# A change to a kernel

A Trainium2 kernel in raw Bass. Each change is traced through the code before it is run; then its result is given, and at the end why.

## The inputs

The reference program's inputs, by name, type and shape:

~~~text
x: float32 [16, 100, 512]
ctx_2048: float32 [16, 361, 512]
mask_1xSxS2_ff0: float32 [1, 100, 361]
L0_attn_w_q: float32 [512, 512]
L0_attn_w_k: float32 [512, 512]
L0_attn_w_v: float32 [512, 512]
L0_attn_w_o: float32 [512, 512]
L0_xattn_Wq: float32 [512, 2048]
L0_xattn_bq: float32 [2048]
L0_xattn_Wk: float32 [512, 512]
L0_xattn_bk: float32 [512]
L0_xattn_Wv: float32 [512, 512]
L0_xattn_bv: float32 [512]
L0_xattn_Wo: float32 [2048, 512]
L0_xattn_qn_w: float32 [128]
L0_xattn_kn_w: float32 [128]
L0_ffn_router_w: float32 [512, 8]
L0_ffn_router_b: float32 [8]
L0_ffn_expert_w: float32 [8, 512, 512]
L0_ffn_expert_b: float32 [8, 512]
L0_ffn_proj_w: float32 [512, 512]
L0_ffn_proj_b: float32 [512]
L0_ffn_norm_w: float32 [512]
~~~

## The kernel

This version passes the check below. Parts that the changes do not touch are left out, as marked.

~~~python
from collections import namedtuple
from contextlib import ExitStack
import concourse.bass as bass
from concourse import mybir
F32 = mybir.dt.float32
F32R = mybir.dt.float32r
U32 = mybir.dt.uint32
BF16 = mybir.dt.bfloat16
I32 = mybir.dt.int32
ALU = mybir.AluOpType
ACT = mybir.ActivationFunctionType
AX = mybir.AxisListType
P = 128
B, S, D = 16, 100, 512
DC = D // P
# ... lines 16 to 18 left out
SH, SHD = 16, 32
SR = P // SHD
# ... lines 21 to 65 left out
def self_attention_phase(nc, sem, head, ctxT, bk, x_nat, xT, w_q, w_k, w_v, w_o, Wq, bq, qn_w, kn_w, causal, ident, ident_s, x1_d, q_d):
    with ExitStack() as ctx:
# ... lines 68 to 77 left out
        carry = sb("a_carry", [S, SR + 1])
# ... lines 79 to 88 left out
        probs = sb("a_probs", [S, SR, DC, S])
        nmax = sb("a_nmax", [S, SH])
        psums = sb("a_psums", [S, SR, DC])
        rinv = sb("a_rinv", [S, SR, DC])
        pT = sb("a_pT", [S, SR, DC, S])
# ... lines 94 to 104 left out
        bank = head.bank
        s_bank = bank[0:SR]
# ... lines 107 to 114 left out
        xT_in, x_in, xT_hi, xT_lo = sem("xT_in"), sem("x_in"), sem("xT_hi"), sem("xT_lo")
# ... lines 116 to 118 left out
        pt_done, pt_ev, v_done, v_ev = sem("pt_done"), sem("pt_ev"), sem("v_done"), sem("v_ev")
# ... lines 120 to 137 left out
        def has_next(pair):
            return not (isinstance(pair, int) and pair >= B // 2 - 1)
        block = ctx.enter_context(nc.Block())
        @block.sync
        def _(sp):
# ... lines 143 to 154 left out
            def body(i, par, pair):
                is_int = isinstance(i, int)
                back, front = not (is_int and i == 0), not (is_int and i == B)
                if par == 0 and has_next(pair):
# ... lines 159 to 194 left out
        def _(pe):
# ... lines 196 to 202 left out
                        mm = pe.matmul(bank[m // 2 if is_q else 2 + m // 2][:, m % 2 * 2 * S:(m % 2 + 1) * 2 * S],
                                       lhsT=w[:, c, m * P:(m + 1) * P], rhs=xTr[:, c, :], start=c == 0, stop=c == DC - 1)
                    if m % 2:
                        mm.then_inc(qs_done if is_q else ks_done, 1)
            def project_next(pair, par, ms):
                if par == 0:
                    project(pair + 1, wk_s, ms, wk_in)
                else:
                    project(pair + 1, wq_s, ms, wq_in)
            def transpose_q(i, n):
                pe.wait_ge(q_rdy, 4 * (i - 1) + n + 1)
                if n < 2:
                    pe.wait_ge(q_ev, 4 * (i - 1) + 3 + n)
                else:
                    pe.wait_ge(qT_lo, 4 * (i - 1) + n - 1)
                for h in range(XG):
                    mm = pe.transpose(bank[4 + n % 2][:, h * S:(h + 1) * S],
                                      qn[:, n, h * XHD:(h + 1) * XHD], ident_s[0:S, 0:S])
                mm.then_inc(qT_done, 1)
            def context_keys(c):
                pe.wait_ge(head.ctx_lo, c + 1)
                if c == 0:
                    keep_busy(pe, first_key_bank(bank, c)[:, 0:P], ident_s, 12)
                pe.wait_ge(head.w_lo, 2)
                product3(pe, first_key_bank(bank, c)[0:KT, :], lambda i: head.ctxh[:, c, i, :], lambda i: head.ctxl[:, c, i, :],
                         lambda i: head.Wkh[:, i, :], lambda i: head.Wkl[:, i, :], range(DC)).then_inc(head.k_done, 1)
            project(0, wk_s, range(DC), wk_in)
            project(0, wq_s, range(DC), wq_in)
            pe.wait_ge(consts, 48)
            def body(i, par, pair):
                is_int = isinstance(i, int)
                back, front = not (is_int and i == 0), not (is_int and i == B)
                if front:
                    pe.wait_ge(qs_ev, 2 * (pair + 1))
                    pe.wait_ge(ks_ev, pair + 1)
                    if par == 1 and has_next(pair):
                        pe.wait_ge(kn_ev, 2 * (pair + 2))
                    cols = slice(par * S, (par + 1) * S)
                    for c in range(DC):
                        for r in range(SR):
                            mm = pe.matmul(s_bank[r][0:S, c * S:(c + 1) * S], lhsT=qTs[r * SHD:(r + 1) * SHD, c, cols],
                                           rhs=kTs[r * SHD:(r + 1) * SHD, c, cols], start=True, stop=True)
                            if c == DC - 1:
                                mm.then_inc(sc_done, 1)
                if front:
                    pe.wait_ge(xT_lo, pair + 1)
                    if is_int and i == 0:
                        keep_busy(pe, bank[6][:, 0:P], ident_s, 8)
                        pe.wait_ge(w_lo, 1)
                    product3(pe, bank[7][0:S, :], lambda c: xTh[:, c, cols], lambda c: xTl[:, c, cols],
                             lambda c: wvh[:, c, :], lambda c: wvl[:, c, :], range(2), last=False)
                if is_int and i == B:
                    context_keys(0)
                if back:
                    wait(pe, x1_rdy, i)
                    for c in range(DC):
                        mm = pe.transpose(bank[6][:, c * S:(c + 1) * S], x1_s[:, c * P:(c + 1) * P], ident_s[0:S, 0:S])
                    mm.then_inc(x1T_done, 1)
                if front:
                    product3(pe, bank[7][0:S, :], lambda c: xTh[:, c, cols], lambda c: xTl[:, c, cols],
                             lambda c: wvh[:, c, :], lambda c: wvl[:, c, :], range(2, DC),
                             first=False).then_inc(v_done, 1)
                if back:
                    wait(pe, x1T_lo, i)
                    for n in range(4):
                        if n >= 2:
                            wait(pe, q_ev, 4 * (i - 1) + n - 1)
                        if is_int and i == 1:
                            pe.wait_ge(w_lo, 3 + n)
                        product3(pe, bank[4 + n % 2][0:S, :], lambda c: x1Th[:, c, :], lambda c: x1Tl[:, c, :],
                                 lambda c: Wqh[:, n, c, :], lambda c: Wql[:, n, c, :], range(DC)).then_inc(qx_done, 1)
                if front:
                    for r in range(SR):
                        if is_int and i == 0:
                            keep_busy(pe, bank[6][:, 0:P], ident_s, 4 if r else 8)
                        pe.wait_ge(pn_rdy, 4 * i + r + 1)
                        for c in range(DC):
                            mm = pe.transpose(s_bank[r][0:S, c * S:(c + 1) * S], probs[:, r, c, :], ident_s[0:S, 0:S])
                        mm.then_inc(pt_done, 1)
                if back:
# ... lines 283 to 298 stand in the diff
                    transpose_q(i, 2)
                    transpose_q(i, 3)
                if is_int and i == B:
                    context_keys(2)
                if front:
                    if has_next(pair):
                        project_next(pair, par, range(1, DC))
                    pe.wait_ge(oT_lo, i + 1)
                    if is_int and i == 0:
                        pe.wait_ge(w_lo, 2)
                    product3(pe, bank[6][0:S, :], lambda c: oTh[:, c, :], lambda c: oTl[:, c, :],
                             lambda c: woh[:, c, :], lambda c: wol[:, c, :], range(DC)).then_inc(y_done, 1)
            over_batches(pe, body)
        @block.scalar
        def _(act):
            def split_hi(n):
                act.wait_ge(w_raw[n % 2], 16 * (n // 2 + 1))
                act.activation(pieces[n][1], stage[:, n % 2], ACT.Copy).then_inc(w_hi, 1)
            def context_weights_hi(n):
                act.wait_ge(head.w_raw[n % 2], 16 * (n // 2 + 1))
                act.activation(head.pieces[n][2], head.pieces[n][1], ACT.Copy).then_inc(head.w_hi, 1)
            def scaled_q(pair, half):
                act.wait_ge(qs_done, 2 * pair + half + 1)
                act.activation(qTs[:, 2 * half:2 * half + 2].rearrange("p c t -> p (c t)"), bank[half][:, 0:4 * S], ACT.Copy,
                               scale=float(SHD) ** -0.5).then_inc(qs_ev, 1)
            def split_xT(pair):
                act.wait_ge(xT_in, 16 * (pair + 1))
                act.activation(xTh[:], xTr[:], ACT.Copy).then_inc(xT_hi, 1)
            def queries_hi(i, n):
                act.wait_ge(qT_done, 4 * (i - 1) + n + 1)
                if not (isinstance(i, int) and i == B and n >= 2):
                    wait(act, q_out[n % 2], 16 * (2 * (i - 1) + n // 2))
                act.activation(q_slot(i, n)[:, 0, :], bank[4 + n % 2][:, 0:XG * S], ACT.Copy,
                               scale=qkw_s[:, 3:4]).then_inc(qT_hi, 1)
            split_xT(0)
            scaled_q(0, 0)
            scaled_q(0, 1)
            split_hi(0)
            split_hi(1)
            def body(i, par, pair):
                is_int = isinstance(i, int)
                back, front = not (is_int and i == 0), not (is_int and i == B)
                if back:
                    wait(act, x1T_done, i)
                    act.activation(x1Th[:].rearrange("p c t -> p (c t)"), bank[6][:, 0:DC * S],
                                   ACT.Copy).then_inc(x1T_hi, 1)
                if is_int and i == B:
                    context_weights_hi(2)
                    context_weights_hi(3)
                if front:
                    for r in range(SR):
                        act.wait_ge(t_rdy, 4 * i + r + 1)
                        for c in range(DC):
                            h = r * DC + c
                            e = act.activation(probs[:, r, c, :], probs[:, r, c, :], ACT.Exp, scale=-1.0,
                                               bias=nmax[:, h:h + 1], accum_out=psums[:, r, c:c + 1])
                        e.then_inc(p_rdy, 1)
                    if is_int and i == 1:
                        split_hi(5)
                    act.wait_ge(v_done, i + 1)
                    act.activation(v_s[:], bank[7][0:S, :], ACT.Copy).then_inc(v_ev, 1)
                    for r in range(SR):
                        act.wait_ge(pt_done, 4 * i + r + 1)
                        act.activation(pT[:, r].rearrange("k c t -> k (c t)"), s_bank[r][0:S, 0:DC * S],
                                       ACT.Copy).then_inc(pt_ev, 1)
                if is_int and i == 0:
                    split_hi(2)
                if back:
                    queries_hi(i, 0)
                    queries_hi(i, 1)
                if front:
                    act.wait_ge(oT_done, i + 1)
                    act.activation(oTh[:].rearrange("p c t -> p (c t)"), bank[7][:, 0:DC * S],
                                   ACT.Copy).then_inc(oT_hi, 1)
                if back:
                    queries_hi(i, 2)
                    queries_hi(i, 3)
                if is_int and i == B - 2:
                    context_weights_hi(0)
                    context_weights_hi(1)
                if par == 1 and has_next(pair):
# ... lines 380 to 387 left out
        def _(dve):
# ... lines 389 to 438 left out
            def body(i, par, pair):
# ... lines 440 to 451 left out
                if front:
                    invert_sums(i, 0)
                    masked(i, 3)
                    for r in range(1, SR):
# ... lines 456 to 494 left out
                if front:
                    if par == 0 and has_next(pair):
# ... lines 497 to 499 left out
                    if par == 1 and has_next(pair):
# ... lines 501 to 510 left out
                    dve.memset(carry[:, SR:SR + 1], 0.0)
# ... lines 512 to 520 left out
        def _(pool):
# ... lines 522 to 534 left out
            def body(i, par, pair):
                is_int = isinstance(i, int)
                back, front = not (is_int and i == 0), not (is_int and i == B)
                if front:
                    for r in range(SR):
# ... lines 540 to 554 left out
                if par == 1 and has_next(pair):
# ... lines 556 to 565 left out
def cross_attention_phase(nc, sem, head, stage, ctxT, Wo, bv, mask, ident_s, router_w, router_b, route_c, expert_w, Ehl, x1_d, q_d, x2_d):
    with ExitStack() as ctx:
# ... lines 568 to 601 left out
        bank = head.bank
# ... lines 603 to 608 left out
        pt_done, pt_hi, pt_lo = sem("b_pt_done"), sem("b_pt_hi"), sem("b_pt_lo")
# ... lines 610 to 648 left out
        def _(sp):
# ... lines 650 to 667 left out
            def body(j, par):
# ... lines 669 to 708 left out
        def _(pe):
            def scores(j, s, h, par):
# ... lines 711 to 716 left out
                k_ = [kTh[:, par, s, 0:SEQ], kTl[:, par, s, 0:SEQ]]
# ... lines 718 to 795 left out
            def body(j, par):
                first, last, past = kinds(j)
                for s in range(1 if past else 4):
# ... lines 799 to 807 left out
                    for h in range(3):
                        if now:
                            scores(j, s, h, par)
# ... lines 811 to 819 left out
                    if now:
                        scores(j, s, 3, par)
# ... lines 822 to 858 left out
        def _(act):
# ... lines 860 to 862 left out
            def keys_hi(jn, c, par):
                act.wait_ge(kt_done, 3 * jn + c + 1)
                act.activation(kTh[:, par, :, c * KT:(c + 1) * KT],
# ... lines 866 to 894 left out
            def body(j, par):
                first, last, past = kinds(j)
                for s in range(1 if past else 4):
# ... lines 898 to 921 left out
                    if s in (2, 3) and not last:
                        keys_hi(j + 1, s - 2, 1 - par)
                    if s == 3 and not last:
                        keys_hi(j + 1, 2, 1 - par)
# ... lines 926 to 929 left out
        def _(dve):
# ... lines 931 to 952 left out
            def keys_lo(jn, c, par):
                dve.wait_ge(kt_hi, 3 * jn + c + 1)
                cols = slice(c * KT, (c + 1) * KT)
                dve.tensor_tensor(kTl[:, par, :, cols],
                                  kv_bank[KEY_T_BANK[c]][:, 0:XKV * KT].rearrange("d (k t) -> d k t", k=XKV),
                                  kTh[:, par, :, cols].bitcast(F32), ALU.subtract).then_inc(kt_lo, 1)
# ... lines 959 to 993 left out
            def body(j, par):
                first, last, past = kinds(j)
                for s in range(1 if past else 4):
                    n, before, now = 4 * j + s, not (first and s == 0), not past
                    for h in range(3):
# ... lines 999 to 1002 left out
                        if s == 3 and h == 0 and not last:
                            keys_lo(j + 1, 0, 1 - par)
# ... lines 1005 to 1036 left out
                    if s == 3 and not last:
                        keys_lo(j + 1, 1, 1 - par)
                        keys_lo(j + 1, 2, 1 - par)
# ... lines 1040 to 1092 left out
        def _(pool):
# ... lines 1094 to 1120 left out
            def body(j, par):
# ... lines 1122 to 1674 left out
        bank = [ctx.enter_context(nc.psum_tensor(f"bank{k}", [P, 512], F32)) for k in range(8)]
# ... lines 1676 to 1743 left out
~~~

## The check

Each version is built for the chip and then run in the instruction-level simulator with its race detector on. The run must end, and the outputs must be finite and agree with the reference within bounds. A version can fail by a data race, a semaphore race, a deadlock, NaN or inf, wrong values, a read of memory that it has not written, or a refusal by the build. The simulator fills memory that was never written with NaN and refuses most reads of bytes that still belong to an earlier tile.

## Change 1, to the kernel above

~~~diff
--- before.py
+++ after.py
@@ -283,16 +283,17 @@
                     transpose_q(i, 0)
                     transpose_q(i, 1)
                 if front:
+                    if has_next(pair):
+                        pe.wait_ge(pt_ev, 4 * i + 3)
+                        project_next(pair, par, range(1))
                     pe.wait_ge(v_ev, i + 1)
-                    for r in range(SR):
-                        pe.wait_ge(pt_ev, 4 * i + r + 1)
-                        for c in range(DC):
+                    pe.wait_ge(pt_ev, 4 * i + SR)
+                    for c in range(DC):
+                        for r in range(SR):
                             h = SR * c + r
                             mm = pe.matmul(bank[7][r * SHD:(r + 1) * SHD, c * S:(c + 1) * S],
                                            lhsT=v_s[:, h * SHD:(h + 1) * SHD], rhs=pT[:, r, c, :], start=True, stop=True)
                     mm.then_inc(oT_done, 1)
-                    if has_next(pair):
-                        project_next(pair, par, range(1))
                 if is_int and i == B:
                     context_keys(1)
                 if back:
~~~

### Trace

1. The diff has one hunk, in the PE body. (a) `project_next(pair, par, range(1))` moves from after the context matmuls to before them, behind a new `pe.wait_ge(pt_ev, 4 * i + 3)`. It touches banks 0 or 2, `xTr`, and `wk_s` or `wq_s`. (b) The four per-r waits on `pt_ev` become one, `4 * i + SR`, after `v_ev`. (c) The loops swap to c outside, r inside; operands and the slices of bank 7 keep their formulas. (d) `oT_done` still rides on the last `mm`.

2. Which bank does the moved projection write? The output is `bank[m // 2 if is_q else 2 + m // 2][:, m % 2 * 2 * S:...]` with m=0, so columns 0:200. At par 0 the K projection writes bank 2; at par 1 the Q projection writes bank 0. `SR = 128 // 32 = 4` and `s_bank = bank[0:SR]`, so both banks held transposed probabilities just before.

3. Has ACT finished reading that bank? ACT runs `for r in range(SR)`, reading `s_bank[r][0:S, 0:DC * S]` and then incrementing `pt_ev`. Each front body adds 4. For i=0, value 3 means r=0,1,2 are copied out; for i=7 it is 31 after 28 from earlier bodies; for i=13, the last even batch of a pair with a successor, it is 55. Bank 2 belongs to r=2, whose increment is the third. Bank 0 belongs to r=0, the first. Bank 3 may still be read by ACT during the projection, but that is a different bank, so the PSUM collision rule is not met.

4. Might DVE still read bank 0 or 2? PE's transposes already overwrote all four banks after `pn_rdy`, so score readers had to be finished there. Older K readers are ahead of `kn_ev` and `ks_ev`, waited on before the scores. The move adds no DVE reader of these banks in the printed lines.

5. Is the split between m=0 and `range(1, DC)` harmful? The m=0 group starts at c=0 and stops at c=3 without interruption. No increment belongs to m=0 (`if m % 2`); m=1 later raises `qs_done` or `ks_done`. m=1 clears written-bits in the bank but leaves m=0's data, and m=0 is complete. Between them PE writes banks 7, 4 and 5 only. The remaining K work writes bank 3 for m=2,3, after the wait for all four `pt_ev`.

6. Can the earlier projection wait for something the context matmuls produce? It reads `xTr` of the next pair at par 0, whose load SP issues under `if par == 0 and has_next(pair)`, the first printed branch of its body. ACT's `split_xT` and DVE's `xT_lo` for the current pair precede it, because PE already passed `xT_lo, pair + 1`. The waits within the load and the head of `project` are left out; nothing printed ties them to `oT_done` or `y_done` of this body. ACT reaches `pt_ev` 4i+3 after `v_done` and `pt_done`, both raised earlier on PE. No printed cycle forms.

7. With `has_next` false (i=14, 15), only `v_ev` and `pt_ev >= 4*i+4` remain: 60 and 64. ACT provides exactly these. For i=0 the full wait is 4. All `pt_ev` increments come from one in-order engine, so no other increment can satisfy 4i+3.

8. Does the single wait cover every `pT` read? Value 4i+4 includes all four r copies, so `pT[:, r, c, :]` is complete for any order. `v_s` is covered by `v_ev >= i + 1`, which also proves that ACT has left bank 7.

9. Does r inside break bank 7? Output is partitions 32r to 32r+31, columns 100c to 100c+99, up to 400 of 512. Each matmul has `start=True, stop=True`. The Trainium skill's PSUM page says that a first matmul clears bits over its bank and quadrant, not data, and different column tiles may share a bank. K is 100 from partition 0 for all, so no differing row tiles arise. Nothing accumulates, and all 16 rectangles are distinct.

10. Does `oT_done` still cover all 16? The final trip is c=3, r=3, the same matmul as formerly. The TensorE page states that MATMULs start and complete in program order, so ACT's read of bank 7 follows them all. The later v projection into bank 7 remains behind `oT_lo`.

11. The riskiest new access is the K projection into bank 2 while ACT is copying bank 3; the wait at 4i+3 closes it exactly. The unseen SP waits leave a small deadlock risk. The printed lines forecast a pass.

Verdict before the run: it passes the check (chance of passing: 90 in 100).

### Result

The version passed the check. It also gave the right result on a Trainium2 chip.

## Why change 1 passed

A near version failed with a data race:

~~~text
PsumBankConflict: PSUM bank conflict (core 0): PE WRITE(bank2) and the earlier Activation READ(bank2) both use PSUM bank 2, partitions 0-31, and nothing orders them: the earlier instruction is Activation instruction #25 and engine PE is only synchronized with Activation instructions through #21.
Prior Instruction I-3320 : ACT Activation wait:S[pt_done]>=3 out=[dt.float32@a_pT_set+800:[[1600, 100], [1, 400]]] in=[dt.float32@bank2_set:[[512, 100], [1, 400]], 0, 1, 0] func=ActivationFunctionType.Copy  update:S[pt_ev]++1
[cut]
~~~

From that version to this one:

~~~diff
--- before.py
+++ after.py
@@ -285,4 +285,5 @@
                 if front:
                     if has_next(pair):
+                        pe.wait_ge(pt_ev, 4 * i + 3)
                         project_next(pair, par, range(1))
                     pe.wait_ge(v_ev, i + 1)
~~~

The risky place is the moved `project_next(pair, par, range(1))`. At par 0 it writes bank 2, columns 0:200, and ACT empties that same bank with the r=2 copy `act.activation(pT[:, r]...)` from `s_bank[r]`. The context matmuls used to stand in front of the projection and carried the `pt_ev` waits.

In this version `pe.wait_ge(pt_ev, 4 * i + 3)` does that job. ACT adds one per r in order, so 4i+3 means that r=0, 1 and 2 have been copied. That covers bank 2 at par 0 and bank 0 at par 1. Only bank 3 may still be read, and the m=0 projection does not write it.

The near version lacks that line. Its message names PE WRITE(bank2) against the Activation read waiting on `S[pt_done]>=3`, with output at `a_pT_set+800`. That is r=2 of batch 0, since 2 × 4 × 100 = 800, and its increment brings `pt_ev` to 3. PE was synchronized with Activation only through #21, and the read is #25.

The deciding rule is in the message and on the PSUM page: two engines on one bank and quadrant must be ordered. The swapped loops still wait for all four copies through `4 * i + SR`, and `mm` still ends on c=3, r=3.

The trace in hindsight. The forecast was right. Step 3 decided it by matching `pt_ev` value 3 to the r=2 copy and bank 2. One detail there is false: "i=13, the last even batch of a pair with a successor". Batch 13 is odd, the last batch with a successor, and its projection writes bank 0; the last even one is 12, whose wait is 51. The count 55 for i=13 is correct. Step 6 rested in part on left-out lines, the head of `project` and the SP waits; the simulator pass settles its deadlock doubt for this build. The right result on the chip is reported separately.

To carry over. When a PE write into a PSUM bank is moved ahead of work that carried semaphore waits, find the last reader of that bank on another engine and check that a wait before the new place counts that reader's own increment or another one that proves that read complete.
